# A change to a kernel

A Trainium2 kernel in raw Bass. Each change is traced through the code before it is run; then its result is given, and at the end why.

## The inputs

The reference program's inputs, by name, type and shape:

~~~text
L0_attn_x: float32 [8, 512, 128]
L0_attn_wq: float32 [128, 128]
L0_attn_wk: float32 [128, 128]
L0_attn_wv: float32 [128, 128]
L0_attn_wo: float32 [128, 128]
L0_attn_w1: float32 [128, 352]
L0_attn_w2: float32 [352, 128]
L0_attn_w3: float32 [128, 352]
L0_attn_ln1_g: float32 [128]
L0_attn_ln1_b: float32 [128]
L0_attn_ln2_g: float32 [128]
L0_attn_ln2_b: float32 [128]
L0_ffn_theta: float32 [128, 128]
L0_ffn_phi: float32 [128, 128]
L0_ffn_theta_noise: float32 [128, 128]
L0_ffn_phi_noise: float32 [128, 128]
~~~

## The kernel

This version passes the check below. Parts that the changes do not touch are left out, as marked.

~~~python
import math
import concourse.bass as bass
import concourse.mybir as mybir
import numpy as np
from contextlib import ExitStack
FP32 = mybir.dt.float32
BF16 = mybir.dt.bfloat16
ALU = mybir.AluOpType
ACT = mybir.ActivationFunctionType
AX = mybir.AxisListType.X
BATCH, SEQ, DIM = 8, 512, 128
HEADS = 16
HD = DIM // HEADS
HIDDEN = 352
P = 128
TILES = SEQ // P
# ... lines 17 to 34 left out
def build(nc, x, cos_t, sin_t, wq, wk, wv, wo, w1, w2, w3, g1, b1, g2, b2,
          theta, phi, theta_n, phi_n, out):
    ctx = ExitStack()
    with ctx:
        def sb(name, shape, dt=FP32):
            return ctx.enter_context(nc.sbuf_tensor(name, shape, dt))
        def sem(name):
            return ctx.enter_context(nc.semaphore(name))
# ... lines 43 to 59 left out
        xt = sb("xt", [P, 2, TILES, P])
        f_st = sb("f_st", [P, 2, TILES, 6])
        f_mv = sb("f_mv", [P, 2, TILES, 2])
        f_negm = sb("f_negm", [P, 2, TILES])
        f_ln = sb("f_ln", [P, 3, TILES])
        f_rs = sb("f_rs", [P, 4, TILES])
        f_vyt = sb("f_vyt", [P, 2, TILES])
        eps_ap = sb("eps_ap", [P, 4])
        n0 = sb("n0", [P, TILES, P])
# ... lines 69 to 76 stand in the diff
        roped = sb("roped", [P, 2, SEQ])
        resid = sb("resid", [P, 2, SEQ])
# ... lines 79 to 95 left out
        hx1 = sb("hx1", [P, TILES, P])
# ... lines 97 to 103 left out
        n3 = sb("n3", [P, TILES, P])
        n3T = sb("n3T", [P, SEQ])
# ... lines 106 to 111 left out
        f_ps = ctx.enter_context(nc.psum_tensor("f_ps", [P, 512], FP32))
        t_ps = ctx.enter_context(nc.psum_tensor("t_ps", [P, 512], FP32))
# ... lines 114 to 121 left out
        x_in = sem("x_in")
        x_stats = sem("x_stats")
        x_mv = sem("x_mv")
        x_negm = sem("x_negm")
# ... lines 126 to 133 stand in the diff
        mag1 = sem("mag1")
        x1_ready = sem("x1_ready")
        x1_stats = sem("x1_stats")
        x1_mv = sem("x1_mv")
        x1_negm = sem("x1_negm")
# ... lines 139 to 141 left out
        vy_ready = sem("vy_ready")
        vy_ln = sem("vy_ln")
# ... lines 144 to 149 stand in the diff
        resid_q = sem("resid_q")
        resid_k = sem("resid_k")
# ... lines 152 to 168 left out
        oT_mm = sem("oT_mm")
        den_done = sem("den_done")
# ... lines 171 to 184 stand in the diff
        silu_u = sem("silu_u")
        x2_stats = sem("x2_stats")
# ... lines 187 to 200 left out
        N_WEIGHTS = 18
        last = BATCH - 1
# ... lines 203 to 216 stand in the diff
                (raw[:, 0, :], theta), (raw[:, 1, :], theta_n), (raw[:, 2, :], phi), (raw[:, 3, :], phi_n),
                (wqk[:, 0, :], wq), (wqk[:, 2, :], wk), (wv_sb[:, :], wv), (cos_sb[:, :], cos_t),
# ... lines 219 to 222 left out
            ):
                sp.dma_start(dst, src).then_inc(weights_in, 16)
            sp.sem_inc(stored, 16)
# ... lines 226 to 231 stand in the diff
                    wait_alone(sp, q_stacked, Q_DMAS * f)
                    wait_alone(sp, k_stacked, K_DMAS * f)
                def spill_q(part, s, n):
                    sp.wait_ge(s, n)
                    sp.dma_start(q_dram[part], parts[:, 0, part, :]).then_inc(q_spilled, 16)
                def spill_k(part, s, n):
                    sp.wait_ge(s, n)
                    sp.dma_start(k_dram[:, part], parts[:, 1, part, :]).then_inc(k_spilled, 16)
                def stack_q(part):
                    wait_alone(sp, q_spilled, 48 * f + 16 * (part + 1))
                    if part == 0 and not (isinstance(f, int) and f < 2):
                        sp.wait_ge(pv_done, 16 * (f - 1))
                    src = q_dram[part].rearrange("(s g d) n -> g d s n", g=2, d=HD)
                    for j in range(len(SLOTS_Q)):
                        for g in range(2) if SLOTS_Q[j] == part else ():
                            sp.dma_start(qz[16 * j + 8 * g:16 * j + 8 * g + 8, p, :, g, :], src[g]).then_inc(q_stacked, 16)
# ... lines 248 to 256 left out
                sp.wait_ge(k_spilled, 48 * (f + 1))
                for row, n in ((0, 3), (48, 2), (80, 1)):
                    sp.dma_start(ks[row:row + 16 * n, p, :, :],
                                 k_dram[:, 0:n].rearrange("s a r n -> (a r) s n")).then_inc(k_stacked, 16)
            def store(w):
# ... lines 262 to 282 stand in the diff
            for n, (t, v) in enumerate(((ident, 0.0), (ident_b, 0.0), (band_mask, 0.0), (causal_mask, 0.0))):
                nc.gpsimd.memset(t[:], v).then_inc(consts_made, 1)
# ... lines 285 to 297 left out
            def norm(dst, src, negm, rs, done):
                for t in range(TILES):
                    ins = nc.gpsimd.tensor_scalar(dst[:, t, :], src[:, t, :], negm[:, t:t + 1], rs[:, t:t + 1],
                                                  ALU.add, ALU.mult)
                ins.then_inc(done, 1)
            def f_n0(f, p):
# ... lines 304 to 315 stand in the diff
            def f_resid_q(f):
                pool.wait_ge(high_ready, 2 * f + 1)
                nc.gpsimd.tensor_tensor(resid[:, 0, :], roped[:, 0, :], parts[:, 0, 0, :], ALU.subtract).then_inc(resid_q, 1)
            def f_low_q(f):
                pool.wait_ge(mid_ready, 2 * f + 1)
                pool.wait_ge(resid_q, f + 1)
                nc.gpsimd.tensor_tensor(parts[:, 0, 2, :], resid[:, 0, :], parts[:, 0, 1, :], ALU.subtract).then_inc(low_q, 1)
# ... lines 323 to 333 left out
            def t_n2(w):
                pool.wait_ge(h_rstd, w + 1)
                wait_alone(pool, h_negm, w + 1)
                norm(n2, h, t_negm[:, 0], t_rs[:, 0], n2_ready)
            def t_u(w, c):
                pool.wait_ge(silu_s, 3 * w + c + 1)
                r = CHUNKS[c][1]
                nc.gpsimd.tensor_tensor(act_up[0:r, c, :], up[0:r, c, :], sg[0:r, 2 + c, :], ALU.mult).then_inc(silu_u, 1)
            def t_n3(w):
# ... lines 343 to 391 stand in the diff
            act.preload_act_table_set("natural_log_exp_and_others")
            def rsqrt(dst, tmp, var, lnsem, done, n):
# ... lines 394 to 399 left out
                nc.scalar.activation(dst, tmp, ACT.Exp, scale=0.5, bias=eps_ap[:, 2:3]).then_inc(done, 1)
            def f_rs0(f):
# ... lines 402 to 413 stand in the diff
            def f_rs1(f):
                act.wait_ge(x1_mv, f + 1)
                rsqrt(f_rs[:, 1, :], f_ln[:, 1, :], f_mv[:, 1, :, 1], x1_lnvar, x1_rstd, f + 1)
            def f_rs2(f):
                act.wait_ge(vy_ready, f + 1)
                rsqrt(f_rs[:, 2, :], f_ln[:, 2, :], f_vyt[:, 1, :], vy_ln, vy_rstd, f + 1)
            def f_high(f, i):
                act.wait_ge(roped_ready, 2 * f + i + 1)
                if not (isinstance(f, int) and f < 1):
                    act.wait_ge(k_spilled if i else q_spilled, 48 * f)
                nc.scalar.activation(parts[:, i, 0, :], roped[:, i, :], ACT.Copy).then_inc(high_ready, 1)
            def f_mid(f, i):
                act.wait_ge(resid_k if i else resid_q, f + 1)
                nc.scalar.activation(parts[:, i, 1, :], resid[:, i, :], ACT.Copy).then_inc(mid_ready, 1)
            def maxT(a, c):
                act.wait_ge(maxT_mm, 4 * a + c + 1)
                if not (isinstance(a, int) and 4 * a + c < 2):
                    act.wait_ge(shift_in, 16 * (4 * a + c - 1))
                nc.scalar.activation(mxT[:, c % 2, :], a_ps[0:16, 1, 0:P], ACT.Copy, scale=-1.0).then_inc(maxT_out, 1)
            def shift(a, p, c):
                act.wait_ge(maxT_out, 4 * a + c + 1)
                dst = qz[SPLIT_ROWS:SHIFT_ROWS, p, 2 * c:2 * c + 2, :, :].rearrange("o s g n -> o (s g n)")
                act.dma_start(dst, mxT[:, c % 2, :]).then_inc(shift_in, 16)
            def exp(b, v):
                kt = (v % 8) // 2
                act.wait_ge(scores, 32 * b + v + 1)
                if not (isinstance(b, int) and 16 * b + v // 2 < 4):
# ... lines 441 to 444 left out
            def o_copy(b, c):
                act.wait_ge(pv_done, 16 * b + 4 * c + 4)
                nc.scalar.activation(o_sb[:, :], o_ps[:, :], ACT.Copy).then_inc(o_out, 1)
            def t_rs0(w):
                act.wait_ge(h_mv, w + 1)
                rsqrt(t_rs[:, 0, :], t_ln[:, 0, :], t_mv[:, 0, :, 1], h_lnvar, h_rstd, w + 1)
            def t_sig(w, c):
                r = CHUNKS[c][1]
                act.wait_ge(tail_dve, 10 * w + 4 + c)
                nc.scalar.activation(sg[0:r, 0, :], up[0:r, c, :], ACT.Exp, scale=-1.0).then_inc(silu_e, 1)
                act.wait_ge(silu_e, 3 * w + c + 1)
                nc.scalar.activation(sg[0:r, 1, :], sg[0:r, 0, :], ACT.Ln, bias=eps_ap[0:r, 3:4]).then_inc(silu_l, 1)
                act.wait_ge(silu_l, 3 * w + c + 1)
                nc.scalar.activation(sg[0:r, 2 + c, :], sg[0:r, 1, :], ACT.Exp, scale=-1.0).then_inc(silu_s, 1)
            def t_rs1(w):
# ... lines 460 to 489 stand in the diff
                    if h == 2 and has_tail:
                        o_copy(w, 3)
                    if h in (10, 18, 26):
                        o_copy(b, h // 8 - 1)
                    if h < 24 and h % 8 == MAXT_AT:
                        maxT(b, h // 8 + 1)
                        shift(b, p, h // 8 + 1)
# ... lines 497 to 502 stand in the diff
                        if h in (13, 15, 17):
# ... lines 504 to 545 stand in the diff
            nc.vector.memset(qz[:], 0.0).then_inc(consts_dve, 1)
            nc.vector.memset(vaug[:], 1.0).then_inc(consts_dve, 1)
# ... lines 548 to 550 left out
            nc.vector.tensor_tensor(ang[:, 0, :], raw[:, 0, :], raw[:, 1, :], ALU.add).then_inc(angles, 1)
            nc.vector.tensor_tensor(ang[:, 1, :], raw[:, 2, :], raw[:, 3, :], ALU.add).then_inc(angles, 1)
            dve.wait_ge(angles, 2)
            nc.vector.tensor_scalar(ang[:, 0, :], ang[:, 0, :], math.pi / 2, None, ALU.add).then_inc(angle_step, 1)
            dve.wait_ge(angle_step, 1)
            big = 1.5 * 2 ** 23
            nc.vector.tensor_scalar(turns[:], ang[:], 1 / (2 * math.pi), big, ALU.mult, ALU.add).then_inc(angle_step, 1)
# ... lines 558 to 560 left out
            nc.vector.scalar_tensor_tensor(out=ang[:], in0=turns[:], scalar=-6.28125, in1=ang[:],
                                           op0=ALU.mult, op1=ALU.add).then_inc(angle_step, 1)
            dve.wait_ge(angle_step, 4)
            nc.vector.scalar_tensor_tensor(out=ang[:], in0=turns[:], scalar=-(2 * math.pi - 6.28125), in1=ang[:],
                                           op0=ALU.mult, op1=ALU.add).then_inc(angle_step, 1)
# ... lines 566 to 573 left out
            def stats(src, st, mv, negm, s_st, s_mv, s_neg, n):
# ... lines 575 to 581 left out
                dve.wait_ge(s_mv, n)
                nc.vector.tensor_scalar(negm, mv[:, :, 0], -1.0, None, ALU.mult).then_inc(s_neg, 1)
# ... lines 584 to 597 stand in the diff
                dve.wait_ge(vy_part, f + 1)
                nc.vector.tensor_tensor(f_vyt[:, 1, :], f_vyt[:, 0, :], f_rs[:, 1, :], ALU.mult).then_inc(vy_ready, 1)
            def f_rs2(f):
# ... lines 601 to 613 stand in the diff
                                      f_ps[:, :].rearrange("p (a d) -> p a d", d=HD)).then_inc(front_dve, 1)
            def f_resid_k(f):
                dve.wait_ge(high_ready, 2 * f + 2)
                nc.vector.tensor_tensor(resid[:, 1, :], roped[:, 1, :], parts[:, 1, 0, :], ALU.subtract).then_inc(resid_k, 1)
            def f_low_k(f):
                dve.wait_ge(mid_ready, 2 * f + 2)
                nc.vector.tensor_tensor(parts[:, 1, 2, :], resid[:, 1, :], parts[:, 1, 1, :], ALU.subtract).then_inc(low_k, 1)
            def amax(a, c, j):
# ... lines 622 to 630 left out
            def o_norm(b, c):
                dve.wait_ge(oT_mm, 4 * b + c + 1)
                oT = o_ps[:, :].rearrange("p (t h n) -> p t h n", t=TILES, h=4)
# ... lines 634 to 704 stand in the diff
                    if h == 3 and has_tail:
# ... lines 706 to 711 stand in the diff
                        if h == 6:
                            t_h(w, 1 - p)
                        if h == 11:
                            t_n2T(w)
                        if h in (12, 13, 14):
                            t_up(w, h - 12)
                        if h in (15, 17, 19):
# ... lines 719 to 759 stand in the diff
            mm = nc.tensor.matmul
            pe.wait_ge(masks_made, 5)
# ... lines 762 to 765 left out
            def transposes(dst, src, done):
                for t in range(TILES):
                    ins = nc.tensor.transpose(dst[:, t * P:(t + 1) * P], src[:, t, :], ident[:, :])
                ins.then_inc(done, 1)
            def spectral(dst, srcT, half, done):
                for i in range(2):
                    t = 2 * half + i
                    ins = mm(dst[:, i * 2 * P:(i + 1) * 2 * P], srcT[:, t * P:(t + 1) * P], spec_w[:, :],
                             start=True, stop=True)
                ins.then_inc(done, 1)
            def f_T0(f):
# ... lines 777 to 789 stand in the diff
                mm(f_ps[:, :], wqk[:, i, :], n1T[:, :], start=True, stop=True).then_inc(front_mm, 1)
            def f_v(f):
                pe.wait_ge(front_dve, 6 * f + 5)
                for t in range(TILES):
                    ins = mm(f_ps[:, t * P:(t + 1) * P], n1T[:, t * P:(t + 1) * P], wv_sb[:, :], start=True, stop=True)
                ins.then_inc(front_mm, 1)
            def amax(a, p, c, j):
# ... lines 797 to 800 left out
                first_ever = isinstance(a, int) and a == 0 and c == 0
# ... lines 802 to 820 left out
            def maxT(a, c):
                pe.wait_ge(max_done, A_USES * (4 * a + c + 1))
                nc.tensor.transpose(a_ps[0:16, 1, 0:P], mx[:, c % 2, :, :, :].rearrange("p s g t -> p (s g t)"),
                                    ident[:, :]).then_inc(maxT_mm, 1)
            def score(b, p, v):
# ... lines 826 to 828 left out
                if not (isinstance(b, int) and 32 * b + v < 3):
# ... lines 830 to 833 left out
            def pv(b, p, s):
                c, kt = divmod(s, 4)
                pe.wait_ge(masked, 16 * b + s + 1)
                if kt == 0 and not (isinstance(b, int) and 4 * b + c < 1):
# ... lines 838 to 844 left out
            def oT(b, c):
                pe.wait_ge(o_out, 4 * b + c + 1)
                for t in range(TILES):
                    ins = nc.tensor.transpose(o_ps[:, t * P:(t + 1) * P], o_sb[:, t * P:(t + 1) * P], ident[:, :])
# ... lines 849 to 855 stand in the diff
                for t in range(TILES):
                    ins = mm(t_ps[:, t * P:(t + 1) * P], attnT[:, t * P:(t + 1) * P], wo_sb[:, :], start=True, stop=True)
# ... lines 858 to 864 stand in the diff
                pe.wait_ge(tail_dve, 10 * w + 3 + i)
                mm(t_ps[0:r, :], (w3_sb if i >= 3 else w1_sb)[:, at:at + r], n2T[:, :], start=True, stop=True).then_inc(tail_mm, 1)
            def t_w2(w, half):
                if half == 0:
                    pe.wait_ge(tail_dve, 10 * w + 9)
                for t in (2 * half, 2 * half + 1):
                    for c, (_, r) in enumerate(CHUNKS):
                        ins = mm(t_ps[:, t * P:(t + 1) * P], gated[0:r, c, t * P:(t + 1) * P], w2_sb[0:r, c, :],
                                 start=(c == 0), stop=(c == 2))
                if half == 1:
# ... lines 875 to 897 stand in the diff
                    uses = MAX_AT[k] if c < 3 else MAX_AT_NEXT[k] if has_front else ()
                    a = (b, p, c + 1) if c < 3 else (f, 1 - p, 0)
                    score(b, p, h)
                    if h == 1 and has_tail:
                        pv(w, 1 - p, 15)
                    if k == MAXT_AT and c < 3 or k == MAXT_AT_NEXT and c == 3 and has_front:
                        maxT(a[0], a[2])
                    for j in uses[0:1]:
                        amax(*a, j)
                    if h == 3 and has_tail:
# ... lines 908 to 910 left out
                    if has_tail:
                        if h == 11:
                            t_n2(w)
                        if h in (12, 13, 14):
                            t_ffn(w, h - 12)
                        if h in (15, 17, 19):
# ... lines 917 to 926 stand in the diff
                        if h == 4:
                            t_attn(w)
# ... lines 929 to 955 stand in the diff
                t_w2(w, 0)
                t_w2(w, 1)
                t_n3(w)
                t_spec(w, 0)
                t_spec(w, 1)
            batches(pe, first, body, tail)
# ... lines 962 to 969 left out
def kernel(**inputs):
# ... lines 971 to 983 left out
    out = nc.dram_tensor("out", (BATCH, SEQ, DIM), FP32, kind="ExternalOutput").ap()
# ... lines 985 to 989 left out
~~~

## The check

Each version is built for the chip and then run in the instruction-level simulator with its race detector on. The run must end, and the outputs must be finite and agree with the reference within bounds. A version can fail by a data race, a semaphore race, a deadlock, NaN or inf, wrong values, a read of memory that it has not written, or a refusal by the build. The simulator fills memory that was never written with NaN and refuses most reads of bytes that still belong to an earlier tile.

## Change 1, to the kernel above

~~~diff
--- before.py
+++ after.py
@@ -69,8 +69,9 @@
         n0T = sb("n0T", [P, SEQ])
         f_sq = sb("f_sq", [P, TILES, 2 * P])
         f_z = sb("f_z", [P, TILES, P])
-        x1 = sb("x1", [P, 2, TILES, P])
+        x1 = sb("x1", [P, TILES, P])
         y = sb("y", [P, 2, TILES, P])
+        xy = sb("xy", [P, 2, TILES, P])
         yn = sb("yn", [P, TILES, P])
         n1T = sb("n1T", [P, SEQ])
         rot = sb("rot", [P, 2, 2, SEQ])
@@ -126,8 +127,9 @@
         x_lnvar = sem("x_lnvar")
         x_rstd = sem("x_rstd")
         n0_ready = sem("n0_ready")
+        early_mm = sem("early_mm")
+        early_act = sem("early_act")
         front_mm = sem("front_mm")
-        front_act = sem("front_act")
         front_dve = sem("front_dve")
         z1_ready = sem("z1_ready")
         lnz1 = sem("lnz1")
@@ -144,6 +146,7 @@
         vy_rstd = sem("vy_rstd")
         rs2_ready = sem("rs2_ready")
         y_ready = sem("y_ready")
+        xy_ready = sem("xy_ready")
         yn_ready = sem("yn_ready")
         roped_ready = sem("roped_ready")
         high_ready = sem("high_ready")
@@ -171,14 +174,14 @@
         attn_done = sem("attn_done")
         tail_mm = sem("tail_mm")
         tail_dve = sem("tail_dve")
-        tail_act = sem("tail_act")
+        late_mm = sem("late_mm")
+        late_act = sem("late_act")
         h_stats = sem("h_stats")
         h_mv = sem("h_mv")
         h_negm = sem("h_negm")
         h_lnvar = sem("h_lnvar")
         h_rstd = sem("h_rstd")
         n2_ready = sem("n2_ready")
-        hx1_ready = sem("hx1_ready")
         silu_e = sem("silu_e")
         silu_l = sem("silu_l")
         silu_s = sem("silu_s")
@@ -203,14 +206,18 @@
         def wait_alone(eng, s, n):
             eng.wait_ge(s, n)
             eng.sem_inc(waits_passed, 1)
-        def batches(eng, front, body, tail):
-            front(0, 0)
-            body(0, 0, True, False)
-            with eng.Fori(0, (BATCH - 2) // 2) as pair:
-                body(2 * pair + 1, 1, True, True)
-                body(2 * pair + 2, 0, True, True)
-            body(last, last % 2, False, True)
-            tail(last, last % 2)
+        def batches(eng, first, body, tail):
+            def peeled(b):
+                body(b, b % 2, b + 2 <= last, b + 1 <= last, b >= 1, b >= 2)
+            first()
+            peeled(0)
+            peeled(1)
+            with eng.Fori(1, BATCH // 2 - 1) as pair:
+                body(2 * pair, 0, True, True, True, True)
+                body(2 * pair + 1, 1, True, True, True, True)
+            peeled(last - 1)
+            peeled(last)
+            tail()
         @block.sync
         def _(sp):
             for dst, src in (
@@ -226,6 +233,8 @@
             def load_x(f, p):
                 if not (isinstance(f, int) and f < 2):
                     wait_alone(sp, x1_ready, f - 1)
+                if not (isinstance(f, int) and f < 1):
+                    wait_alone(sp, x_in, 16 * f)
                 sp.dma_start(xt[:, p, :, :], x[f].rearrange("(t p) d -> p t d", p=P)).then_inc(x_in, 16)
             def stack(f, p):
                 if not (isinstance(f, int) and f < 1):
@@ -262,21 +271,20 @@
                 wait_alone(sp, x3_ready, w + 1)
                 sp.dma_start(out[w].rearrange("(t p) d -> p t d", p=P), x3[:, :, :]).then_inc(stored, 16)
             def step(f, p):
-                stack(f, p)
                 if not (isinstance(f, int) and f == last):
                     load_x(f + 1, 1 - p)
-                if not (isinstance(f, int) and f < 2):
-                    store(f - 2)
+                stack(f, p)
+                if not (isinstance(f, int) and f < 3):
+                    store(f - 3)
             load_x(0, 0)
-            step(0, 0)
-            step(1, 1)
+            for f in range(3):
+                step(f, f % 2)
             with sp.Fori(1, BATCH // 2 - 1) as pair:
-                step(2 * pair, 0)
                 step(2 * pair + 1, 1)
-            step(BATCH - 2, 0)
+                step(2 * pair + 2, 0)
             step(last, 1)
-            store(BATCH - 2)
-            store(last)
+            for w in range(BATCH - 3, BATCH):
+                store(w)
             sp.wait_ge(stored, 16 * BATCH + 16)
         @block.gpsimd
         def _(pool):
@@ -304,12 +312,14 @@
                 pool.wait_ge(x_rstd, f + 1)
                 wait_alone(pool, x_negm, f + 1)
                 norm(n0, xt[:, p], f_negm[:, 0], f_rs[:, 0], n0_ready)
-            def f_yn(f, p):
+            def f_yn(f):
                 pool.wait_ge(rs2_ready, f + 1)
                 wait_alone(pool, x1_negm, f + 1)
-                norm(yn, x1[:, p], f_negm[:, 1], f_rs[:, 3], yn_ready)
+                norm(yn, x1, f_negm[:, 1], f_rs[:, 3], yn_ready)
             def f_y(f, p):
-                norm(y[:, p], x1[:, p], f_negm[:, 1], f_rs[:, 1], y_ready)
+                norm(y[:, p], x1, f_negm[:, 1], f_rs[:, 1], y_ready)
+                pool.wait_ge(y_ready, f + 1)
+                nc.gpsimd.tensor_tensor(xy[:, p, :, :], x1[:, :, :], y[:, p, :, :], ALU.add).then_inc(xy_ready, 1)
             def f_rope(f, i):
                 pool.wait_ge(front_dve, 6 * f + 3 + 2 * i)
                 nc.gpsimd.tensor_tensor(roped[:, i, :], rot[:, i, 0, :], rot[:, i, 1, :], ALU.add).then_inc(roped_ready, 1)
@@ -343,49 +353,52 @@
                 pool.wait_ge(x2_rstd, w + 1)
                 wait_alone(pool, x2_negm, w + 1)
                 norm(n3, x2, t_negm[:, 1], t_rs[:, 1], n3_ready)
-            def first(f, p):
-                f_n0(f, p)
-                f_yn(f, p)
-                f_y(f, p)
-                f_rope(f, 0)
-                f_resid_q(f)
-                f_low_q(f)
-                f_rope(f, 1)
-            def body(b, p, has_front, has_tail):
+            def first():
+                f_n0(0, 0)
+                f_yn(0)
+                f_y(0, 0)
+                f_rope(0, 0)
+                f_resid_q(0)
+                f_rope(0, 1)
+                f_low_q(0)
+                f_n0(1, 1)
+            def body(b, p, has_early, has_front, has_tail, has_late):
                 f, w = b + 1, b - 1
                 for h in range(UNITS):
                     if h % 2 == 1:
                         mask(b, h // 2)
+                    if has_early:
+                        if h == 14:
+                            f_n0(b + 2, p)
                     if has_front:
-                        if h == 1:
-                            f_n0(f, 1 - p)
-                        if h == 11:
-                            f_yn(f, 1 - p)
-                        if h == 12:
-                            f_y(f, 1 - p)
-                        if h == 15:
+                        if h == 3:
+                            f_yn(f)
+                        if h == 8:
                             f_rope(f, 0)
-                        if h == 17:
+                        if h == 10:
                             f_resid_q(f)
                             f_rope(f, 1)
-                        if h == 19:
+                        if h == 12:
                             f_low_q(f)
+                        if h == 20:
+                            f_y(f, 1 - p)
+                    if has_late:
+                        if h == 1:
+                            t_n3(b - 2)
                     if has_tail:
                         if h == 9:
                             t_n2(w)
                         if h in (14, 16, 18):
                             t_u(w, (h - 14) // 2)
-                        if h == 25:
-                            t_n3(w)
-            def tail(w, p):
-                t_n2(w)
+            def tail():
+                t_n3(last - 1)
+                t_n2(last)
                 for c in range(3):
-                    t_u(w, c)
-                t_n3(w)
+                    t_u(last, c)
+                t_n3(last)
             batches(pool, first, body, tail)
         @block.scalar
         def _(act):
-            act.sem_inc(tail_act, 3)
             act.wait_ge(angles, 6)
             nc.scalar.activation(spec_w[:, 0:P], ang[:, 0, :], ACT.Sin).then_inc(spec_ready, 1)
             nc.scalar.activation(spec_w[:, P:2 * P], ang[:, 1, :], ACT.Sin).then_inc(spec_ready, 1)
@@ -402,12 +415,12 @@
                 act.wait_ge(x_mv, f + 1)
                 rsqrt(f_rs[:, 0, :], f_ln[:, 0, :], f_mv[:, 0, :, 1], x_lnvar, x_rstd, f + 1)
             def f_n0T(f):
-                act.wait_ge(front_mm, 9 * f + 1)
-                nc.scalar.activation(n0T[:, :], f_ps[:, :], ACT.Copy).then_inc(front_act, 1)
+                act.wait_ge(early_mm, 3 * f + 1)
+                nc.scalar.activation(n0T[:, :], f_ps[:, :], ACT.Copy).then_inc(early_act, 1)
             def f_square(f, half):
-                act.wait_ge(front_mm, 9 * f + 2 + half)
+                act.wait_ge(early_mm, 3 * f + 2 + half)
                 nc.scalar.activation(f_sq[:, 2 * half:2 * half + 2, :].rearrange("p t n -> p (t n)"), f_ps[:, :],
-                                     ACT.Square).then_inc(front_act, 1)
+                                     ACT.Square).then_inc(early_act, 1)
             def f_mag1(f):
                 act.wait_ge(z1_ready, f + 1)
                 magnitude(f_z[:, :, :], f_z[:, :, :], f_z[:, :, :], lnz1, mag1, f + 1)
@@ -460,30 +473,32 @@
                 act.wait_ge(x2_mv, w + 1)
                 rsqrt(t_rs[:, 1, :], t_ln[:, 1, :], t_mv[:, 1, :, 1], x2_lnvar, x2_rstd, w + 1)
             def t_n3T(w):
-                act.wait_ge(tail_mm, 13 * w + 11)
-                nc.scalar.activation(n3T[:, :], t_ps[:, :], ACT.Copy).then_inc(tail_act, 1)
+                act.wait_ge(late_mm, 3 * w + 1)
+                nc.scalar.activation(n3T[:, :], t_ps[:, :], ACT.Copy).then_inc(late_act, 1)
             def t_square(w, half):
-                act.wait_ge(tail_mm, 13 * w + 12 + half)
+                act.wait_ge(late_mm, 3 * w + 2 + half)
                 nc.scalar.activation(t_sq[:, 2 * half:2 * half + 2, :].rearrange("p t n -> p (t n)"), t_ps[:, :],
-                                     ACT.Square).then_inc(tail_act, 1)
+                                     ACT.Square).then_inc(late_act, 1)
             def t_mag2(w):
                 act.wait_ge(z2_ready, w + 1)
                 magnitude(t_z[:, :, :], t_z[:, :, :], t_z[:, :, :], lnz2, mag2, w + 1)
-            def first(f, p):
-                f_rs0(f)
-                f_n0T(f)
-                f_square(f, 0)
-                f_square(f, 1)
-                f_mag1(f)
-                f_rs1(f)
-                f_rs2(f)
-                f_high(f, 0)
-                f_mid(f, 0)
-                f_high(f, 1)
-                f_mid(f, 1)
-                maxT(f, 0)
-                shift(f, p, 0)
-            def body(b, p, has_front, has_tail):
+            def first():
+                for f in range(2):
+                    f_rs0(f)
+                    f_n0T(f)
+                    f_square(f, 0)
+                    f_square(f, 1)
+                    f_mag1(f)
+                    if f == 0:
+                        f_rs1(0)
+                        f_rs2(0)
+                        f_high(0, 0)
+                        f_mid(0, 0)
+                        f_high(0, 1)
+                        f_mid(0, 1)
+                maxT(0, 0)
+                shift(0, 0, 0)
+            def body(b, p, has_early, has_front, has_tail, has_late):
                 f, w = b + 1, b - 1
                 for h in range(UNITS):
                     exp(b, h)
@@ -497,6 +512,13 @@
                     if h == 24 + MAXT_AT_NEXT and has_front:
                         maxT(f, 0)
                         shift(f, 1 - p, 0)
+                    if has_late:
+                        if h == 7:
+                            t_n3T(b - 2)
+                        if h in (8, 9):
+                            t_square(b - 2, h - 8)
+                        if h == 11:
+                            t_mag2(b - 2)
                     if has_tail:
                         if h == 8:
                             t_rs0(w)
@@ -504,42 +526,41 @@
                             t_sig(w, (h - 13) // 2)
                         if h == 24:
                             t_rs1(w)
-                        if h == 26:
-                            t_n3T(w)
-                        if h in (27, 28):
-                            t_square(w, h - 27)
-                        if h == 30:
-                            t_mag2(w)
                     if has_front:
-                        if h == 0:
-                            f_rs0(f)
-                        if h == 3:
-                            f_n0T(f)
-                        if h in (4, 5):
-                            f_square(f, h - 4)
-                        if h == 7:
-                            f_mag1(f)
+                        if h == 1:
+                            f_rs1(f)
+                        if h == 2:
+                            f_rs2(f)
                         if h == 9:
-                            f_rs1(f)
-                        if h == 10:
-                            f_rs2(f)
-                        if h == 16:
                             f_high(f, 0)
-                        if h == 18:
+                        if h == 11:
                             f_high(f, 1)
                             f_mid(f, 0)
-                        if h == 20:
+                        if h == 13:
                             f_mid(f, 1)
-            def tail(w, p):
-                o_copy(w, 3)
-                t_rs0(w)
+                    if has_early:
+                        if h == 13:
+                            f_rs0(b + 2)
+                        if h == 18:
+                            f_n0T(b + 2)
+                        if h in (19, 20):
+                            f_square(b + 2, h - 19)
+                        if h == 22:
+                            f_mag1(b + 2)
+            def tail():
+                o_copy(last, 3)
+                t_n3T(last - 1)
+                t_square(last - 1, 0)
+                t_square(last - 1, 1)
+                t_rs0(last)
+                t_mag2(last - 1)
                 for c in range(3):
-                    t_sig(w, c)
-                t_rs1(w)
-                t_n3T(w)
-                t_square(w, 0)
-                t_square(w, 1)
-                t_mag2(w)
+                    t_sig(last, c)
+                t_rs1(last)
+                t_n3T(last)
+                t_square(last, 0)
+                t_square(last, 1)
+                t_mag2(last)
             batches(act, first, body, tail)
         @block.vector
         def _(dve):
@@ -584,14 +605,14 @@
             def f_stats0(f, p):
                 dve.wait_ge(x_in, 16 * (f + 1))
                 stats(xt[:, p], f_st[:, 0], f_mv[:, 0], f_negm[:, 0, :], x_stats, x_mv, x_negm, f + 1)
+            def f_z1(f):
+                dve.wait_ge(early_act, 3 * f + 3)
+                nc.vector.tensor_tensor(f_z[:, :, :], f_sq[:, :, 0:P], f_sq[:, :, P:2 * P], ALU.add).then_inc(z1_ready, 1)
             def f_x1(f, p):
-                dve.wait_ge(front_act, 3 * f + 3)
-                nc.vector.tensor_tensor(f_z[:, :, :], f_sq[:, :, 0:P], f_sq[:, :, P:2 * P], ALU.add).then_inc(z1_ready, 1)
-            def f_x1b(f, p):
                 dve.wait_ge(mag1, f + 1)
-                nc.vector.tensor_tensor(x1[:, p, :, :], xt[:, p, :, :], f_z[:, :, :], ALU.add).then_inc(x1_ready, 1)
+                nc.vector.tensor_tensor(x1[:, :, :], xt[:, p, :, :], f_z[:, :, :], ALU.add).then_inc(x1_ready, 1)
                 dve.wait_ge(x1_ready, f + 1)
-                stats(x1[:, p], f_st[:, 1], f_mv[:, 1], f_negm[:, 1, :], x1_stats, x1_mv, x1_negm, f + 1)
+                stats(x1, f_st[:, 1], f_mv[:, 1], f_negm[:, 1, :], x1_stats, x1_mv, x1_negm, f + 1)
             def f_vy(f):
                 dve.wait_ge(x1_rstd, f + 1)
                 nc.vector.tensor_tensor(f_vyt[:, 0, :], f_mv[:, 1, :, 1], f_rs[:, 1, :], ALU.mult).then_inc(vy_part, 1)
@@ -601,13 +622,13 @@
                 dve.wait_ge(vy_rstd, f + 1)
                 nc.vector.tensor_tensor(f_rs[:, 3, :], f_rs[:, 1, :], f_rs[:, 2, :], ALU.mult).then_inc(rs2_ready, 1)
             def f_n1T(f):
-                dve.wait_ge(front_mm, 9 * f + 4)
+                dve.wait_ge(front_mm, 6 * f + 1)
                 nc.vector.tensor_scalar(n1T[:, :], f_ps[:, :], gb[:, 0:1], gb[:, 1:2], ALU.mult, ALU.add).then_inc(front_dve, 1)
             def f_rot(f, i, j):
-                dve.wait_ge(front_mm, 9 * f + 5 + 2 * i + j)
+                dve.wait_ge(front_mm, 6 * f + 2 + 2 * i + j)
                 nc.vector.tensor_tensor(rot[:, i, j, :], f_ps[:, :], (sin_sb if j else cos_sb)[:, :], ALU.mult).then_inc(front_dve, 1)
             def f_v(f, p):
-                dve.wait_ge(front_mm, 9 * f + 9)
+                dve.wait_ge(front_mm, 6 * f + 6)
                 if not (isinstance(f, int) and f < 2):
                     dve.wait_ge(pv_done, 16 * (f - 1))
                 nc.vector.tensor_copy(vaug[:, p, :, :, 0:HD].rearrange("p t h d -> p (t h) d"),
@@ -634,71 +655,69 @@
                 nc.vector.reciprocal(rden[:, :, :], oT[:, :, :, HD]).then_inc(den_done, 1)
                 dve.wait_ge(den_done, 4 * b + c + 1)
                 if c == 0 and not (isinstance(b, int) and b < 1):
-                    dve.wait_ge(tail_mm, 13 * (b - 1) + 1)
+                    dve.wait_ge(tail_mm, 10 * (b - 1) + 1)
                 for t in range(TILES):
                     dst = attn[:, t, 32 * c:32 * c + 32].rearrange("p (h d) -> p h d", h=4)
                     ins = nc.vector.tensor_tensor(dst, oT[:, t, :, 0:HD],
                                                   rden[:, t, :].unsqueeze(2).to_broadcast([P, 4, HD]), ALU.mult)
                 ins.then_inc(attn_done, 1)
             def t_attnT(w):
-                dve.wait_ge(tail_mm, 13 * w + 1)
+                dve.wait_ge(tail_mm, 10 * w + 1)
                 nc.vector.tensor_copy(attnT[:, :], t_ps[:, :]).then_inc(tail_dve, 1)
             def t_h(w, p):
-                wait_alone(dve, y_ready, w + 1)
-                dve.wait_ge(tail_mm, 13 * w + 2)
+                wait_alone(dve, xy_ready, w + 1)
+                dve.wait_ge(tail_mm, 10 * w + 2)
                 nc.vector.tensor_tensor(h[:, :, :], t_ps[:, :].rearrange("p (t n) -> p t n", t=TILES),
-                                        y[:, p, :, :], ALU.add).then_inc(tail_dve, 1)
+                                        y[:, p, :, :], ALU.add)
+                nc.vector.tensor_tensor(hx1[:, :, :], t_ps[:, :].rearrange("p (t n) -> p t n", t=TILES),
+                                        xy[:, p, :, :], ALU.add).then_inc(tail_dve, 1)
                 dve.wait_ge(tail_dve, 10 * w + 2)
-                nc.vector.tensor_tensor(hx1[:, :, :], h[:, :, :], x1[:, p, :, :], ALU.add).then_inc(hx1_ready, 1)
                 stats(h, t_st[:, 0], t_mv[:, 0], t_negm[:, 0, :], h_stats, h_mv, h_negm, w + 1)
             def t_n2T(w):
-                dve.wait_ge(tail_mm, 13 * w + 3)
+                dve.wait_ge(tail_mm, 10 * w + 3)
                 nc.vector.tensor_scalar(n2T[:, :], t_ps[:, :], gb[:, 2:3], gb[:, 3:4], ALU.mult, ALU.add).then_inc(tail_dve, 1)
             def t_up(w, c):
                 r = CHUNKS[c][1]
-                dve.wait_ge(tail_mm, 13 * w + 4 + c)
+                dve.wait_ge(tail_mm, 10 * w + 4 + c)
                 nc.vector.tensor_scalar(up[0:r, c, :], t_ps[0:r, :], -43.0, None, ALU.max).then_inc(tail_dve, 1)
             def t_gate(w, c):
                 r = CHUNKS[c][1]
-                dve.wait_ge(tail_mm, 13 * w + 7 + c)
+                dve.wait_ge(tail_mm, 10 * w + 7 + c)
                 dve.wait_ge(silu_u, 3 * w + c + 1)
                 nc.vector.tensor_tensor(gated[0:r, c, :], t_ps[0:r, :], act_up[0:r, c, :], ALU.mult).then_inc(tail_dve, 1)
             def t_x2(w):
-                dve.wait_ge(tail_mm, 13 * w + 10)
-                dve.wait_ge(hx1_ready, w + 1)
+                dve.wait_ge(tail_mm, 10 * w + 10)
                 nc.vector.tensor_tensor(x2[:, :, :], t_ps[:, :].rearrange("p (t n) -> p t n", t=TILES),
                                         hx1[:, :, :], ALU.add).then_inc(tail_dve, 1)
                 dve.wait_ge(tail_dve, 10 * w + 10)
                 stats(x2, t_st[:, 1], t_mv[:, 1], t_negm[:, 1, :], x2_stats, x2_mv, x2_negm, w + 1)
             def t_z2(w):
-                dve.wait_ge(tail_act, 3 * w + 6)
+                dve.wait_ge(late_act, 3 * w + 3)
                 nc.vector.tensor_tensor(t_z[:, :, :], t_sq[:, :, 0:P], t_sq[:, :, P:2 * P], ALU.add).then_inc(z2_ready, 1)
             def t_x3(w):
                 dve.wait_ge(mag2, w + 1)
                 dve.wait_ge(stored, 16 * w + 16)
                 nc.vector.tensor_tensor(x3[:, :, :], x2[:, :, :], t_z[:, :, :], ALU.add).then_inc(x3_ready, 1)
-            def first(f, p):
-                f_stats0(f, p)
-                f_x1(f, p)
-                f_x1b(f, p)
-                f_vy(f)
-                f_rs2(f)
-                f_n1T(f)
-                f_rot(f, 0, 0)
-                f_rot(f, 0, 1)
-                f_rot(f, 1, 0)
-                f_rot(f, 1, 1)
-                f_v(f, p)
-                f_resid_k(f)
-                f_low_k(f)
+            def first():
+                f_stats0(0, 0)
+                f_z1(0)
+                f_x1(0, 0)
+                f_vy(0)
+                f_rs2(0)
+                f_n1T(0)
+                for i in range(4):
+                    f_rot(0, i // 2, i % 2)
+                f_v(0, 0)
+                f_resid_k(0)
+                f_low_k(0)
+                f_stats0(1, 1)
+                f_z1(1)
                 for j in range(A_USES):
-                    amax(f, 0, j)
-            def body(b, p, has_front, has_tail):
+                    amax(0, 0, j)
+            def body(b, p, has_early, has_front, has_tail, has_late):
                 f, w = b + 1, b - 1
                 for h in range(UNITS):
                     c, k = divmod(h, 8)
-                    if h == 0 and has_front:
-                        f_stats0(f, 1 - p)
                     if c < 3 or has_front:
                         for j in (MAX_AT if c < 3 else MAX_AT_NEXT)[k]:
                             amax(*((b, c + 1) if c < 3 else (f, 0)), j)
@@ -706,6 +725,11 @@
                         o_norm(w, 3)
                     if h in (11, 19, 27):
                         o_norm(b, h // 8 - 1)
+                    if has_late:
+                        if h == 10:
+                            t_z2(b - 2)
+                        if h == 12:
+                            t_x3(b - 2)
                     if has_tail:
                         if h == 4:
                             t_attnT(w)
@@ -719,41 +743,42 @@
                             t_gate(w, (h - 15) // 2)
                         if h == 22:
                             t_x2(w)
-                        if h == 29:
-                            t_z2(w)
-                        if h == 31:
-                            t_x3(w)
                     if has_front:
-                        if h == 6:
+                        if h == 0:
                             f_x1(f, 1 - p)
-                        if h == 8:
-                            f_x1b(f, 1 - p)
-                        if h == 9:
+                        if h == 1:
                             f_vy(f)
+                        if h == 2:
+                            f_rs2(f)
+                        if h == 5:
+                            f_n1T(f)
+                        if h in (6, 7, 8, 9):
+                            f_rot(f, (h - 6) // 2, h % 2)
                         if h == 10:
-                            f_rs2(f)
+                            f_v(f, 1 - p)
                         if h == 12:
-                            f_n1T(f)
-                        if h in (13, 14, 15, 16):
-                            f_rot(f, (h - 13) // 2, (h - 13) % 2)
-                        if h == 17:
-                            f_v(f, 1 - p)
-                        if h == 19:
                             f_resid_k(f)
+                        if h == 14:
+                            f_low_k(f)
+                    if has_early:
+                        if h == 12:
+                            f_stats0(b + 2, p)
                         if h == 21:
-                            f_low_k(f)
-            def tail(w, p):
-                o_norm(w, 3)
-                t_attnT(w)
-                t_h(w, p)
-                t_n2T(w)
+                            f_z1(b + 2)
+            def tail():
+                o_norm(last, 3)
+                t_attnT(last)
+                t_h(last, last % 2)
+                t_z2(last - 1)
+                t_n2T(last)
+                t_x3(last - 1)
                 for c in range(3):
-                    t_up(w, c)
+                    t_up(last, c)
                 for c in range(3):
-                    t_gate(w, c)
-                t_x2(w)
-                t_z2(w)
-                t_x3(w)
+                    t_gate(last, c)
+                t_x2(last)
+                t_z2(last)
+                t_x3(last)
             batches(dve, first, body, tail)
         @block.tensor
         def _(pe):
@@ -777,13 +802,13 @@
                 pe.wait_ge(n0_ready, f + 1)
                 if not (isinstance(f, int) and f < 1):
                     pe.wait_ge(front_dve, 6 * f)
-                transposes(f_ps, n0, front_mm)
+                transposes(f_ps, n0, early_mm)
             def f_spec(f, half):
-                pe.wait_ge(front_act, 3 * f + 1 + half)
-                spectral(f_ps, n0T, half, front_mm)
+                pe.wait_ge(early_act, 3 * f + 1 + half)
+                spectral(f_ps, n0T, half, early_mm)
             def f_T1(f):
                 pe.wait_ge(yn_ready, f + 1)
-                pe.wait_ge(front_act, 3 * f + 3)
+                pe.wait_ge(early_act, 3 * f + 3)
                 transposes(f_ps, yn, front_mm)
             def f_proj(f, i):
                 pe.wait_ge(front_dve, 6 * f + 1 + i)
@@ -849,7 +874,8 @@
                 ins.then_inc(oT_mm, 1)
             def t_attn(w):
                 pe.wait_ge(attn_done, 4 * w + 4)
-                pe.wait_ge(tail_act, 3 * w + 3)
+                if not (isinstance(w, int) and w < 1):
+                    pe.wait_ge(tail_dve, 10 * w)
                 transposes(t_ps, attn, tail_mm)
             def t_wo(w):
                 pe.wait_ge(tail_dve, 10 * w + 1)
@@ -858,7 +884,10 @@
                 ins.then_inc(tail_mm, 1)
             def t_n2(w):
                 pe.wait_ge(n2_ready, w + 1)
-                pe.wait_ge(tail_dve, 10 * w + 2)
+                if isinstance(w, int) and w < 1:
+                    pe.wait_ge(tail_dve, 2)
+                else:
+                    pe.wait_ge(late_act, 3 * w)
                 transposes(t_ps, n2, tail_mm)
             def t_ffn(w, i):
                 at, r = CHUNKS[i % 3]
@@ -875,23 +904,28 @@
                     ins.then_inc(tail_mm, 1)
             def t_n3(w):
                 pe.wait_ge(n3_ready, w + 1)
-                pe.wait_ge(tail_dve, 10 * w + 10)
-                transposes(t_ps, n3, tail_mm)
+                if isinstance(w, int) and w == last:
+                    pe.wait_ge(tail_dve, 10 * w + 10)
+                else:
+                    pe.wait_ge(tail_dve, 10 * w + 12)
+                transposes(t_ps, n3, late_mm)
             def t_spec(w, half):
-                pe.wait_ge(tail_act, 3 * w + 4 + half)
-                spectral(t_ps, n3T, half, tail_mm)
-            def first(f, p):
-                f_T0(f)
-                f_spec(f, 0)
-                f_spec(f, 1)
-                f_T1(f)
-                for i in range(4):
-                    f_proj(f, i)
-                f_v(f)
+                pe.wait_ge(late_act, 3 * w + 1 + half)
+                spectral(t_ps, n3T, half, late_mm)
+            def first():
+                for f in range(2):
+                    f_T0(f)
+                    f_spec(f, 0)
+                    f_spec(f, 1)
+                    if f == 0:
+                        f_T1(0)
+                        for i in range(4):
+                            f_proj(0, i)
+                        f_v(0)
                 for j in range(A_USES):
-                    amax(f, p, 0, j)
-                maxT(f, 0)
-            def body(b, p, has_front, has_tail):
+                    amax(0, 0, 0, j)
+                maxT(0, 0)
+            def body(b, p, has_early, has_front, has_tail, has_late):
                 f, w = b + 1, b - 1
                 for h in range(UNITS):
                     c, k = divmod(h, 8)
@@ -917,10 +951,11 @@
                             t_ffn(w, 3 + (h - 15) // 2)
                         if h in (20, 21):
                             t_w2(w, h - 20)
-                        if h == 26:
-                            t_n3(w)
-                        if h in (27, 28):
-                            t_spec(w, h - 27)
+                    if has_late:
+                        if h == 7:
+                            t_n3(b - 2)
+                        if h in (8, 9):
+                            t_spec(b - 2, h - 8)
                     for j in uses[1:]:
                         amax(*a, j)
                     if has_tail:
@@ -929,27 +964,32 @@
                         if h == 5:
                             t_wo(w)
                     if has_front:
-                        if h == 3:
-                            f_T0(f)
-                        if h in (4, 5):
-                            f_spec(f, h - 4)
-                        if h == 12:
+                        if h == 5:
                             f_T1(f)
-                        if h in (13, 14, 15, 16):
-                            f_proj(f, h - 13)
-                        if h == 17:
+                        if h in (6, 7, 8, 9):
+                            f_proj(f, h - 6)
+                        if h == 10:
                             f_v(f)
+                    if has_early:
+                        if h == 18:
+                            f_T0(b + 2)
+                        if h in (19, 20):
+                            f_spec(b + 2, h - 19)
                     if h % 2 == 1 and h >= 5:
                         s = (h - 3) // 2
                         if s % 4 == 1:
                             pv(b, p, s - 1)
                         if s % 4 != 0:
                             pv(b, p, s)
-            def tail(w, p):
+            def tail():
+                w, p = last, last % 2
                 pv(w, p, 15)
                 oT(w, 3)
                 t_attn(w)
                 t_wo(w)
+                t_n3(w - 1)
+                t_spec(w - 1, 0)
+                t_spec(w - 1, 1)
                 t_n2(w)
                 for i in range(6):
                     t_ffn(w, i)
~~~

### Trace

1. Hunks in order.
   - `x1` loses its parity axis; `xy` [P,2,TILES,P] is new, a net +2048 bytes per partition.
   - Semaphores in: `early_mm`, `early_act`, `late_mm`, `late_act`, `xy_ready`. Out: `front_act`, `tail_act`, `hx1_ready`.
   - `batches`: bodies 0, 1, 6, 7 are peeled; `Fori(1, 3)` runs 2..5. Four flags.
   - SP: `load_x` moves before `stack` and gains an `x_in` wait; stores lag by 3.
   - Pool: `f_y` also writes `xy`, at h=20; `t_n3` runs one body later; `f_n0` one body earlier.
   - ACT, DVE, PE: work on `f_ps` splits into early (b+2) and front (b+1), work on `t_ps` into tail (b-1) and late (b-2); counts change.

2. Coverage. `peeled(b)` has early for b<=5, front for b<=6, tail for b>=1, late for b>=2. Early runs 0, 1 in `first`, then 2..7. Front runs 0, then 1..7. Tail runs 0..6, then 7 in `tail()`. Late runs 0..5, then 6 and 7 in `tail()`. Each batch is served once per stage.

3. Counts. `early_mm` gets 3 per f (T0, two spec); waits are 3f+1, 3f+2+half. `early_act` gets 3. `front_mm` gets T1, four proj, v = 6; waits are 6f+1, 6f+2..6f+5, 6f+6. `tail_mm` gets attn, wo, n2, six ffn, w2 = 10. `tail_dve` gets attnT, one from `t_h`, n2T, 3 up, 3 gate, x2 = 10. `late_mm` and `late_act` get 3 each. All waits match.

4. `f_ps`. Can T0 of f+1 overwrite live front data? `f_T0(b+2)` waits `front_dve, 6 * f` = 6(b+2), which is `f_v(b+1)`'s read, DVE h=10. `f_T1(f)` waits `early_act, 3 * f + 3`, after both squares. Spec half 1 waits for square half 0. The bank is always handed over.

5. `t_ps` in body b, w=b-1: attn(w) h=4, wo(w) h=5, n3(w-1) h=7, spec h=8,9, n2(w) h=11, ffn, w2. n3 waits `10 * w + 12` with its own w one lower, so 10(b-1)+2: both `t_h` reads, since the increment sits on the second instruction. n2 waits `late_act, 3 * w`, which for w=1 is 3: square 1 of batch 0. attn(w) waits `tail_dve, 10 * w`, the x2 read. For w=0, `t_n2` waits 2. In `tail()`, n3(6) waits 72 = 10*7+2 and n3(7) waits 80. Every handover has a wait.

6. `t_h` drops an increment on its first instruction. Is `h` complete for `stats`? VectorE is strict FIFO by the Trainium skill's Tensor page; the second add lies between, and `dve.wait_ge(tail_dve, 10 * w + 2)` waits on that later instruction. The skill's Vector page warns of unsynchronised read-after-write on this engine; this wait answers it. `hx1` is covered by the same wait, so losing `hx1_ready` costs nothing. Each add has one PSUM input.

7. Single-buffered `x1`: can `f_x1(f+1)` on DVE at body f, h=0 overwrite `x1` while Pool's `f_y(f)` (body f-1, h=20) still reads it? `mag1` does not order it: its chain goes back to `f_n0(f+1)` at h=14, before h=20. Another chain does. DVE runs `o_norm(b, 2)` at h=27 of body b=f-1, waiting `oT_mm, 4 * b + c + 1`; `oT` waits `o_out`; `o_copy(b,2)` waits `pv_done` 16b+12; `pv` 11 waits `masked` 16b+12, which is `mask(b, 11)` at Pool h=23, after the `xy` add. The body of `mask` is left out, but `pv`'s wait is printed. Pool cores may run apart, yet each is FIFO and an instruction completes only when all eight have finished, so that mask's completion covers the earlier add on every core.

8. First trip of the same hazard: `f_x1(1)` in body 0 waits `mag1` 2, reaching `f_n0(1, 1)`, which Pool issues after `f_y(0, 0)` in `first`. Batch 2 uses body 0's h=27. `f_negm[:, 1]` and `f_rs[:, 1]` follow: `f_rs1` waits `x1_mv` of the new x1.

9. `y`/`xy` parity: `f_y(b+1)` overwrites what `t_h(b-1)` reads in the same body. Pool's `t_n2(w)` at h=9 waits `h_rstd, w + 1`, which comes from `t_h(w)`'s stats, and precedes h=20. Body 0 is a first use. The reader waits `xy_ready, w + 1`; the `xy` add waits `y_ready, f + 1`. Operands are SBUF only, legal for GpSimd.

10. Early buffers. `n0`: `f_n0(f)` waits `x_rstd`, and ACT's `f_rs0(f)` follows `f_n0T(f-1)`, which waited for that transpose. `f_sq`: square(f) descends from `front_dve` 6f, behind `f_z1(f-1)` on DVE. `f_z`: `f_z1(b+2)` at h=21 follows `f_x1(b+1)` at h=0. `f_negm[:, 0]` is rewritten after `f_z1` of the batch before, hence after its n0.

11. Late buffers. x2(w) is read by `t_n3` and by `t_x3` at h=12; x2(w+1) is written at h=22 of that body. `t_rs[:, 1]` is rewritten at h=24. `t_sq` reuse follows `t_mag2`'s `z2_ready` wait; `t_z` reuse on DVE follows the `tail_dve, 10 * w + 10` wait after `t_x2`, which stands between `t_x3` and the next `t_z2`. In `tail()`, x3(6) precedes x2(7), and `t_mag2(6)` precedes square(7).

12. SP. load F overwrites the slot of F-2: `x1_ready, F-1` says x1(F-2) is finished, which implies n0(F-2). Two loads no longer overlap, as `x_in, 16 * f` stands before the next load; `f_stats0`'s count is thus unambiguous. Stores: steps 3..7 store 0..4, then 5, 6, 7. `t_x3(5)` needs `stored` 96 = initial 16 + five stores; store(4) is in step 7, behind only stack(7), produced in body 6. No cycle.

13. Deadlock inside a body: DVE x1 h=0, ACT rs1 h=1, DVE vy h=1, ACT rs2 h=2, DVE rs2 h=2, Pool yn h=3, PE T1 h=5, rot h=6..9, Pool rope h=8/10, ACT high h=9/11, mid h=11/13, low h=12/14. Early: stats h=12, rs0 h=13, n0 h=14, T0 h=18, z1 h=21, mag1 h=22. Late: n3 h=1, n3T h=7, z2 h=10, mag2 h=11, x3 h=12. Each waits on an earlier or same-unit item with no reverse wait. `f_v` waits `pv_done` 16(f-1)=16b, finished by PE's `pv(w, 1 - p, 15)` at h=1. In `first`, ACT mid(0,0) needs `resid_q`, issued before rope 1. `tail()` orders agree: PE n3(6) after wo(7), ACT n3T(6) before rs0(7), DVE z2(6) after h(7).

14. Space: the full sum cannot be formed from what is printed; growth is 2 KiB. Net two semaphores are added.

15. Weighing: the riskiest access is the single-buffer `x1` rewrite, closed by `dve.wait_ge(oT_mm, 4 * b + c + 1)` reaching back to the mask after `f_y`. No fault was found, so the version is expected to pass; the residual risk is left-out lines and space.

Verdict before the run: it passes the check (chance of passing: 85 in 100).

### Result

The version passed the check.

## Why change 1 passed

A near version failed with a semaphore race:

~~~text
SemaphoreRace: DVE (I-2720) waits for semaphore $108 x_in >= 16, which can be met by SP (I-71) (incremented it to 16) and also by SP (I-72) (incremented it to 32): on hardware the wait may pass after either.
~~~

From that version to this one:

~~~diff
--- before.py
+++ after.py
@@ -234,4 +234,6 @@
                 if not (isinstance(f, int) and f < 2):
                     wait_alone(sp, x1_ready, f - 1)
+                if not (isinstance(f, int) and f < 1):
+                    wait_alone(sp, x_in, 16 * f)
                 sp.dma_start(xt[:, p, :, :], x[f].rearrange("(t p) d -> p t d", p=P)).then_inc(x_in, 16)
             def stack(f, p):
~~~

The most fragile place is the SP queue. `step` now issues `load_x(f + 1, 1 - p)` before `stack(f, p)`, so the second load follows `load_x(0, 0)` with no `stack` between. Both increment `x_in` by 16, and `f_stats0` waits `x_in, 16 * (f + 1)`, which is 16 for batch 0.

In the earlier kernel `stack(f, p)` came first. Its `wait_alone(sp, q_spilled, 48 * f + 16 * (part + 1))` could pass only after batch f had been loaded and processed, so the old order kept the loads apart.

The added `wait_alone(sp, x_in, 16 * f)` replaces that protection: load f is issued only once the previous loads have reached 16f. For f below 2 no `x1_ready` wait stands in the way.

The near version lacks only these two lines. Its message names the DVE wait `x_in >= 16`, which I-71 (to 16) or I-72 (to 32) can meet; these are likely loads 0 and 1.

The rule comes from the message and from the Trainium skill's DMA page: two DMAs in flight on one semaphore can fill each other's count before the first has fully landed. Stale `xt` on a chip is not run.

The trace in hindsight. The forecast was right. Step 12 decided it: it names the `x_in, 16 * f` wait and says it makes `f_stats0`'s count unambiguous, the fault that the near run shows.

One phrase there is false. "Two loads no longer overlap" implies that they did before; the old `stack(f, p)` before `load_x(f + 1, 1 - p)` already kept them apart, and the move created the risk.

Step 15 names `x1` as the riskiest access; its chain in step 7 recounts correctly (`masked` 16b+12, `oT_mm` 4b+3), but rests on the left-out `mask` and its increment. Step 14 could form no space total; the pass settles that for the build, and finds no cycle against step 13.

To carry over. When a DMA is moved ahead of work whose waits used to separate it from the previous DMA on the same semaphore, check that the new issue is still ordered after the previous DMA's full count, or after the wait that counts it, be it by a wait on its own queue or through a chain of other waits.
